# A change to a kernel

A Trainium2 kernel in raw Bass. Each change is traced through the code before it is run; then its result is given, and at the end why.

## The inputs

From the reference program:

~~~python
kernel_name = 'mk_cond_resid_d1_seqx_r2_bb4d94'
~~~

The reference program's inputs, by name, type and shape:

~~~text
x: float32 [64, 128, 512]
fside_16xSxS_0: float32 [16, 128, 128]
cond_64: float32 [64, 64]
mask_BxS_bk0: bool [64, 128]
L0_cond_g_in: float32 [512]
L0_cond_null_attn_bias: float32 [16]
L0_cond_Wq: float32 [512, 1024]
L0_cond_Wkv: float32 [512, 128]
L0_cond_Wo: float32 [1024, 512]
L0_cond_g_out: float32 [512]
~~~

## The kernel

This version passes the check below.

~~~python
from contextlib import ExitStack
import concourse.bass as bass
from concourse import mybir
F32 = mybir.dt.float32
F32R = mybir.dt.float32r
U8 = mybir.dt.uint8
ALU = mybir.AluOpType
ACT = mybir.ActivationFunctionType
P = 128
B, N, DIM = 64, 128, 512
H, DH = 16, 64
INNER = H * DH
EPS = 1e-5
SCALE = DH ** -0.5
MASKED = 1e38
KT = DIM // P
WP = 4
KX = 2
XT = KT // KX
OT = INNER // P
GB = 2
TOK = GB * N
GROUPS = B // GB
HC = 4
CB = H // HC
CG = GB * CB
PAIRS = GROUPS // 2
CP = 2 * CG
QT = INNER // P
LAG_SUM, LAG_T, LAG_PV, LAG_HEADS, LAG_O = 1, 2, 3, 4, 5
FRONT = {
    0: [("q", 6, 0), ("q", 7, 0)],
    1: [("x", 0, 1), ("x", 1, 1)],
    2: [("kv", 0, 1)],
    3: [("q", 0, 1)],
    4: [("q", 1, 1), ("v", 0, 1)],
    5: [("q", 2, 1)],
    6: [("q", 3, 1), ("q", 4, 1)],
    7: [("q", 5, 1)],
}
STEP_K_LO = 5
USE = {part[:2]: j for j, part in enumerate(sorted((part for parts in FRONT.values() for part in parts),
                                                   key=lambda part: -part[2]))}
USES = len(USE)
READ = {part: j for j, part in enumerate(part for part in USE if part[0] != "kv")}
READS = len(READ)
PROLOGUE = [(kind, i) for kind, i in USE if (kind, i, 0) not in FRONT[0]]
STEP_STATS, STEP_XN = 3, 4
STEP_MASK = CG - 1
STEP_OUT_STATS, STEP_OUT_NORM, STEP_OUT_ADD = 0, 1, 2
TAIL = CB + STEP_OUT_ADD + 1
def attention_block(nc, x, attn_bias, null_kv, mask, g_in, null_bias, wq, wkv, wo, g_out, out):
    x_pairs = x.rearrange("(q r) p d -> q p r d", r=2 * GB)
    out_pairs = out.rearrange("(q r) p d -> q p r d", r=2 * GB)
    mask_pairs = mask.rearrange("(q r) n -> q (r n)", r=2 * GB)
    with ExitStack() as ctx:
        def sb(name, shape, dt=F32):
            return ctx.enter_context(nc.sbuf_tensor(name, shape, dt))
        def psum(name, shape):
            return ctx.enter_context(nc.psum_tensor(name, shape, F32))
        def sem(name):
            return ctx.enter_context(nc.semaphore(name))
        small = sb("small", [P, 64])
        columns = iter(range(64))
        def cols(width, rows=P):
            first = [next(columns) for _ in range(width)][0]
            return small[0:rows, first:first + width]
        ident = sb("ident", [P, P])
        wq_hi, wq_lo = sb("wq_hi", [P, KT, INNER], F32R), sb("wq_lo", [P, KT, INNER], F32R)
        wkv_hi, wkv_lo = sb("wkv_hi", [P, KT, 2 * DH], F32R), sb("wkv_lo", [P, KT, 2 * DH], F32R)
        wo_hi, wo_lo = sb("wo_hi", [P, OT, DIM], F32R), sb("wo_lo", [P, OT, DIM], F32R)
        w_raw = sb("w_raw", [P, WP, KT * INNER // WP])
        bias_c = sb("bias_c", [P, H, N])
        nb_row = sb("nb_row", [P, H])
        gin_col = cols(KT)
        gout_row = sb("gout_row", [P, DIM])
        nk_col = cols(1, rows=DH)
        k_shift = cols(1, rows=DH)
        nv_col = cols(1)
        v_shift = cols(1)
        minus_one = cols(2)
        eps_col = cols(2)
        pow_col = cols(2)
        x_in = sb("x_in", [P, 2, GB, DIM])
        x_res = sb("x_res", [P, 2, GB, DIM])
        mask_u8 = sb("mask_u8", [P, 2, GB, N], U8)
        mask_add = sb("mask_add", [P, 2, GB, N])
        x_stats = sb("x_stats", [P, GB, 6])
        x_mv = sb("x_mv", [P, GB, 2])
        x_var = cols(GB)
        x_rstd = cols(GB)
        x_mr = cols(GB)
        x_shift = cols(GB)
        xn = sb("xn", [P, GB, DIM])
        xt_hi, xt_lo = sb("xt_hi", [P, KT, TOK], F32R), sb("xt_lo", [P, KT, TOK], F32R)
        k_raw = sb("k_raw", [DH, TOK])
        v_raw = sb("v_raw", [P, TOK])
        keys = sb("keys", [P, 2, GB, 2, N], F32R)
        v_hi, v_lo = sb("v_hi", [P, 2, GB, 3 * DH], F32R), sb("v_lo", [P, 2, GB, 3 * DH], F32R)
        q_sb = sb("q_sb", [P, 2, H, TOK], F32R)
        bias_b = sb("bias_b", [P, 2, HC, N])
        s_low = sb("s_low", [P, HC, N])
        logit = sb("logit", [P, 2, HC, N + 1])
        neg_max = sb("neg_max", [P, 2, HC])
        w_exp = sb("w_exp", [P, 2, HC, N + 1])
        w_sum = sb("w_sum", [P, 2, HC])
        w_inv = sb("w_inv", [P, 2, HC])
        w_nrm = sb("w_nrm", [P, 2, HC, N])
        wt_hi, wt_lo = sb("wt_hi", [P, 2, HC, N], F32R), sb("wt_lo", [P, 2, HC, N], F32R)
        o_hi, o_lo = sb("o_hi", [P, 2, 2, N], F32R), sb("o_lo", [P, 2, 2, N], F32R)
        y_stats = sb("y_stats", [P, 2, 6])
        y_mv = sb("y_mv", [P, 2, 2])
        y_var = cols(2)
        y_rstd = cols(2)
        y_shift = cols(2)
        y_nrm = sb("y_nrm", [P, 2, DIM])
        y_out = sb("y_out", [P, 2, DIM])
        ps_s = psum("ps_s", [P, HC, 2, N])
        ps_wt = psum("ps_wt", [P, HC, N])
        ps_pv = psum("ps_pv", [P, 2, N])
        ps_proj = [psum(f"ps_proj{i}", [P, 512]) for i in range(2)]
        ps_o = [psum(f"ps_o{i}", [P, DIM]) for i in range(2)]
        ld_const = sem("ld_const")
        ld_wkv = sem("ld_wkv")
        ld_wq, ld_wo = [sem(f"ld_wq{i}") for i in range(WP)], [sem(f"ld_wo{i}") for i in range(WP)]
        ld_bias = sem("ld_bias")
        ld_x = [sem(f"ld_x{i}") for i in range(2)]
        ld_mask = [sem(f"ld_mask{i}") for i in range(2)]
        x_copied = [sem(f"x_copied{i}") for i in range(2)]
        stored = [sem(f"stored{i}") for i in range(2)]
        ident_zero, ident_made = sem("ident_zero"), sem("ident_made")
        filled = sem("filled")
        waits_taken = sem("waits_taken")
        wkv_hi_made, wkv_lo_made = sem("wkv_hi_made"), sem("wkv_lo_made")
        wq_hi_made, wq_lo_made, wo_hi_made = sem("wq_hi_made"), sem("wq_lo_made"), sem("wo_hi_made")
        wo_lo_by_dve, wo_lo_by_pool = sem("wo_lo_by_dve"), sem("wo_lo_by_pool")
        shifts_made = sem("shifts_made")
        bias_shifted, bias_made = sem("bias_shifted"), sem("bias_made")
        mask_made = sem("mask_made")
        x_stat_made, x_mv_made, x_var_made = sem("x_stat_made"), sem("x_mv_made"), sem("x_var_made")
        x_rstd_made, x_mr_made, x_shift_made = sem("x_rstd_made"), sem("x_mr_made"), sem("x_shift_made")
        xn_made = sem("xn_made")
        proj_done = sem("proj_done")
        proj_read = sem("proj_read")
        xt_hi_made = sem("xt_hi_made")
        k_raw_made, v_raw_made = sem("k_raw_made"), sem("v_raw_made")
        k_hi_made, k_lo_made = sem("k_hi_made"), sem("k_lo_made")
        v_hi_made = sem("v_hi_made")
        q_hi_made = sem("q_hi_made")
        s_done, s_low_made, s_read = sem("s_done"), sem("s_low_made"), sem("s_read")
        bias_b_made = sem("bias_b_made")
        exp_made, inv_made, nrm_made = sem("exp_made"), sem("inv_made"), sem("nrm_made")
        wt_done, wt_hi_made, wt_lo_made = sem("wt_done"), sem("wt_hi_made"), sem("wt_lo_made")
        pv_done, o_hi_made, o_lo_made = sem("pv_done"), sem("o_hi_made"), sem("o_lo_made")
        o_done = sem("o_done")
        y_stat_made, y_mv_made, y_var_made, y_rstd_made, y_shift_made = (
            sem("y_stat_made"), sem("y_mv_made"), sem("y_var_made"), sem("y_rstd_made"), sem("y_shift_made"))
        y_nrm_made, y_g_made, y_out_made = sem("y_nrm_made"), sem("y_g_made"), sem("y_out_made")
        CONST_LOADS = 6
        wkv_raw = w_nrm[:, 0].rearrange("p h n -> p (h n)")
        def wq_piece(w, i):
            return w[:, :, INNER // WP * i:INNER // WP * (i + 1)]
        def wo_piece(w, i):
            return w[:, OT // WP * i:OT // WP * (i + 1)]
        def raw_piece(i, k):
            return w_raw[:, i].rearrange("p (k n) -> p k n", k=k)
        def wait(eng, s, value):
            if isinstance(value, int) and value <= 0:
                return
            eng.wait_ge(s, value)
        def apart(eng):
            eng.sem_inc(waits_taken, 1)
        def run_pairs(eng, body):
            body(0, True, False)
            with eng.Fori(1, PAIRS - 1) as p:
                body(p, False, False)
            body(PAIRS - 1, False, True)
        def steps(last):
            return range(CP + (TAIL if last else 0))
        def live(t, lag, first, last):
            return not (first and t < lag) and t - lag < CP
        def out_batch(p, t, step, first, last):
            back = t // CB - 2
            if t % CB != step or (first and back < 0) or (last and back >= 2 * GB):
                return None
            return 2 * GB * p + back, (t - 2 * CB) % CP
        def front_parts(p, t, first, last):
            if (first and t < 0) or t >= CP:
                return
            for kind, i, ahead in FRONT[t % CG]:
                if last and t // CG + ahead == 2:
                    continue
                yield 2 * p + t // CG + ahead, (t // CG + ahead) % 2, kind, i
        block = ctx.enter_context(nc.Block())
        @block.sync
        def _(sp):
            def copy_x(q, k):
                sp.wait_ge(ld_x[k], 16 * (q + 1))
                apart(sp)
                sp.dma_start(x_res[:, k], x_in[:, k]).then_inc(x_copied[k], 16)
            def reload_x(q, k):
                sp.wait_ge(x_copied[k], 16 * q)
                apart(sp)
                sp.wait_ge(xn_made, GB * (2 * q + k - 1))
                apart(sp)
                sp.wait_ge(mask_made, 2 * q + k - 1)
                apart(sp)
                load_x(q, k)
            def load_x(q, k):
                sp.dma_start(x_in[:, k], x_pairs[q, :, GB * k:GB * (k + 1), :]).then_inc(ld_x[k], 16)
                sp.dma_start(mask_u8[:, k].rearrange("p b n -> p (b n)"),
                             mask_pairs[q, TOK * k:TOK * (k + 1)].partition_broadcast(P)).then_inc(ld_mask[k], 16)
            load_x(0, 0)
            sp.dma_start(wkv_raw.rearrange("p (k n) -> p k n", k=KT),
                         wkv.rearrange("(k p) n -> p k n", p=P)).then_inc(ld_wkv, 16)
            sp.dma_start(gin_col[:], g_in.rearrange("(k p) -> p k", p=P),
                         allow_slow_non_contiguous=True).then_inc(ld_const, 16)
            sp.dma_start(nk_col[:], null_kv[0].rearrange("(d o) -> d o", o=1)).then_inc(ld_const, 16)
            for half in range(2):
                sp.dma_start(nv_col[DH * half:DH * (half + 1)],
                             null_kv[1].rearrange("(d o) -> d o", o=1)).then_inc(ld_const, 16)
            for i in range(WP):
                sp.dma_start(raw_piece(i, KT), wq_piece(wq.rearrange("(k p) n -> p k n", p=P), i)).then_inc(ld_wq[i], 16)
            sp.dma_start(nb_row[:], null_bias.partition_broadcast(P)).then_inc(ld_const, 16)
            sp.dma_start(gout_row[:], g_out.partition_broadcast(P)).then_inc(ld_const, 16)
            sp.dma_start(bias_c[:], attn_bias.rearrange("h i j -> i h j")).then_inc(ld_bias, 16)
            load_x(0, 1)
            for i in range(WP):
                sp.wait_ge(wq_lo_made, i + 1)
                sp.dma_start(raw_piece(i, OT // WP), wo_piece(wo.rearrange("(k p) n -> p k n", p=P), i)).then_inc(ld_wo[i], 16)
            for k in range(2):
                copy_x(0, k)
            for k in range(2):
                reload_x(1, k)
            def body(p, copies, loads):
                for k in range(2):
                    for b in range(GB):
                        sp.wait_ge(y_out_made, GB * (2 * p + k) + b + 1)
                        apart(sp)
                        sp.dma_start(out_pairs[p, :, GB * k + b, :], y_out[:, b]).then_inc(stored[b], 16)
                    if copies:
                        copy_x(p + 1, k)
                    if loads:
                        reload_x(p + 2, k)
            with sp.Fori(0, PAIRS - 2) as p:
                body(p, True, True)
            body(PAIRS - 2, True, False)
            body(PAIRS - 1, False, False)
            for b in range(GB):
                sp.wait_ge(stored[b], 16 * GROUPS)
        @block.tensor
        def _(pe):
            def scores(n, g, t):
                b, c, slot = t // CB % GB, t % CB, t // CG
                if b == 0:
                    wait(pe, proj_read, READS * g + READ["q", HC // 2 * (c + 1) - 1] + 1)
                    if c == 0:
                        wait(pe, k_lo_made, g + 1)
                for u in range(2):
                    wait(pe, s_read, 2 * n + u - 1)
                    for i in range(2):
                        h = HC * c + 2 * u + i
                        mm = pe.matmul(ps_s[:, 2 * u + i].rearrange("p a n -> p (a n)"), q_sb[:, slot, h, N * b:N * (b + 1)],
                                       keys[:, slot, b].rearrange("p a n -> p (a n)"), start=True, stop=True)
                    mm.then_inc(s_done, 1)
            def weights_t(n, t):
                s = t % 2
                wait(pe, nrm_made, n + 1)
                wait(pe, wt_lo_made, n)
                for i in range(HC):
                    mm = pe.transpose(ps_wt[:, i], w_nrm[:, s, i], ident[:])
                mm.then_inc(wt_done, 1)
            def values(n, g, t):
                b, s, slot = t // CB % GB, t % 2, t // CG % 2
                wait(pe, wt_lo_made, n + 1)
                wait(pe, o_lo_made, n)
                if t % CG == 0:
                    wait(pe, proj_read, READS * g + READ["v", 0] + 1)
                even, odd = slice(DH, 3 * DH), slice(0, 2 * DH)
                todo = [(v, w, par) for v, w in ((v_hi, wt_hi), (v_lo, wt_hi), (v_hi, wt_lo)) for par in range(2)]
                for j, (v, w, par) in enumerate(todo):
                    mm = pe.matmul(ps_pv[:], v[:, slot, b, odd if par else even], w[:, s, par::2],
                                   start=(j == 0), stop=(j == len(todo) - 1))
                mm.then_inc(pv_done, 1)
            def project_out(n, batch, t):
                b, c, s = t // CB % GB, t % CB, t % 2
                wait(pe, o_lo_made, n + 1)
                if c == 0:
                    wait(pe, y_nrm_made, batch - 1)
                todo = [(o, w, i) for i in range(2) for o, w in ((o_hi, wo_hi), (o_hi, wo_lo), (o_lo, wo_hi))]
                for j, (o, w, i) in enumerate(todo):
                    mm = pe.matmul(ps_o[b][:], o[:, s, i], w[:, 2 * c + i],
                                   start=(c == 0 and j == 0), stop=(c == CB - 1 and j == len(todo) - 1))
                mm.then_inc(o_done, 1)
            def project(ps, f, w_hi, w_lo, cols):
                todo = [(k, w, xt) for k in range(KT) for w, xt in ((w_hi, xt_hi), (w_lo, xt_hi), (w_hi, xt_lo))]
                for j, (k, w, xt) in enumerate(todo):
                    mm = pe.matmul(ps[:, 0:TOK], w[:, k, cols], xt[:, k], start=(j == 0), stop=(j == len(todo) - 1))
                return mm
            def front(f, kind, i):
                use = USE[kind, i]
                ps = ps_proj[use % 2]
                before, part = f + (use - 2) // USES, list(USE)[(use - 2) % USES]
                if part[0] == "kv":
                    wait(pe, v_raw_made, before + 1)
                else:
                    wait(pe, proj_read, READS * before + READ[part] + 1)
                if kind == "x":
                    if i == 0:
                        wait(pe, xn_made, GB * (f + 1))
                    for j in range(KX * GB):
                        k, b = KX * i + j // GB, j % GB
                        mm = pe.transpose(ps[:, N * j:N * (j + 1)], xn[:, b, P * k:P * (k + 1)], ident[:])
                elif kind == "kv":
                    wait(pe, proj_read, READS * f + XT)
                    mm = project(ps, f, wkv_hi, wkv_lo, slice(0, 2 * DH))
                elif kind == "v":
                    wait(pe, v_raw_made, f + 1)
                    apart(pe)
                    for b in range(GB):
                        mm = pe.transpose(ps[:, DH * b:DH * (b + 1)], v_raw[DH:P, N * b:N * (b + 1)], ident[DH:P, DH:P])
                else:
                    mm = project(ps, f, wq_hi, wq_lo, slice(P * i, P * (i + 1)))
                mm.then_inc(proj_done, 1)
            pe.wait_ge(ident_made, 1)
            for kind, i in PROLOGUE:
                if kind == "kv":
                    pe.wait_ge(wkv_lo_made, 1)
                if kind == "q":
                    pe.wait_ge(wq_lo_made, i * WP // QT + 1)
                front(0, kind, i)
            scores(0, 0, 0)
            def body(p, first, last):
                for t in steps(last):
                    n = CP * p + t
                    if live(t, LAG_T, first, last):
                        weights_t(n - LAG_T, t - LAG_T)
                    if first and t == LAG_O:
                        pe.wait_ge(wo_lo_by_dve, WP // 2)
                        pe.wait_ge(wo_lo_by_pool, WP // 2)
                    if live(t, LAG_O, first, last):
                        project_out(n - LAG_O, 2 * GB * p + (t - LAG_O) // CB, (t - LAG_O) % CP)
                    if t + 1 < CP + (not last):
                        scores(n + 1, 2 * p + (t + 1) // CG, (t + 1) % CP)
                    if live(t, LAG_PV, first, last):
                        values(n - LAG_PV, 2 * p + (t - LAG_PV) // CG, (t - LAG_PV) % CP)
                    for f, slot, kind, i in front_parts(p, t, first, last):
                        front(f, kind, i)
            run_pairs(pe, body)
        @block.vector
        def _(dve):
            def logits(n, g, t):
                b, c, s = t // CB % GB, t % CB, t % 2
                wait(dve, bias_b_made, n + 1)
                wait(dve, s_done, 2 * n + 2)
                wait(dve, s_read, 2 * n)
                nc.vector.tensor_tensor(s_low[:], ps_s[:, :, 1], bias_b[:, s], ALU.add).then_inc(s_low_made, 1)
                wait(dve, exp_made, n - 1)
                for u in range(2):
                    wait(dve, s_low_made, n + 1)
                    apart(dve)
                    for i in range(2):
                        j = 2 * u + i
                        ins = nc.vector.tensor_tensor_reduce(
                            logit[:, s, j, 0:N], ps_s[:, j, 0], s_low[:, j], -1.0, 0.0, ALU.add, ALU.min,
                            neg_max[:, s, j:j + 1])
                    ins.then_inc(s_read, 1)
            def inverse(n, t):
                s = t % 2
                wait(dve, exp_made, n + 1)
                wait(dve, nrm_made, n - 1)
                nc.vector.reciprocal(w_inv[:, s], w_sum[:, s]).then_inc(inv_made, 1)
            def weights_lo(n, t):
                s = t % 2
                wait(dve, wt_hi_made, n + 1)
                wait(dve, pv_done, n - 1)
                nc.vector.tensor_tensor(wt_lo[:, s], ps_wt[:], wt_hi[:, s].bitcast(F32),
                                        ALU.subtract).then_inc(wt_lo_made, 1)
            def heads_lo(n, t):
                s = t % 2
                wait(dve, o_hi_made, n + 1)
                wait(dve, o_done, n - 1)
                nc.vector.scalar_tensor_tensor(out=o_lo[:, s], in0=ps_pv[:], scalar=nv_col[:, 0:1],
                                               in1=o_hi[:, s].bitcast(F32), op0=ALU.add,
                                               op1=ALU.subtract).then_inc(o_lo_made, 1)
            def out_stats(batch, t):
                b = t // CB % GB
                wait(dve, o_done, CB * (batch + 1))
                wait(dve, y_mv_made, batch)
                nc.vector.bn_stats(y_stats[:, b], ps_o[b][:]).then_inc(y_stat_made, 1)
                wait(dve, y_stat_made, batch + 1)
                wait(dve, y_shift_made, batch - 1)
                apart(dve)
                nc.vector.bn_aggr(y_mv[:, b], y_stats[:, b]).then_inc(y_mv_made, 1)
            def x_stats_of(f, k):
                wait(dve, ld_x[k], 8 * (f - k) + 16)
                for b in range(GB):
                    wait(dve, x_mv_made, GB * f + b - 1)
                    nc.vector.bn_stats(x_stats[:, b], x_in[:, k, b]).then_inc(x_stat_made, 1)
                wait(dve, x_shift_made, f)
                for b in range(GB):
                    wait(dve, x_stat_made, GB * f + b + 1)
                    apart(dve)
                    nc.vector.bn_aggr(x_mv[:, b], x_stats[:, b]).then_inc(x_mv_made, 1)
            def mask_of(f, k):
                wait(dve, ld_mask[k], 8 * (f - k) + 16)
                wait(dve, bias_b_made, CG * (f - 1))
                nc.vector.tensor_scalar(mask_add[:, k], mask_u8[:, k], MASKED, -MASKED, ALU.mult,
                                        ALU.add).then_inc(mask_made, 1)
            def front(f, slot, kind, i):
                use = USE[kind, i]
                ps = ps_proj[use % 2]
                if kind == "x":
                    wait(dve, xt_hi_made, KT * f + KX * (i + 1))
                    for j in range(KX):
                        k = KX * i + j
                        ins = nc.vector.scalar_tensor_tensor(
                            out=xt_lo[:, k], in0=ps[:, TOK * j:TOK * (j + 1)], scalar=gin_col[:, k:k + 1],
                            in1=xt_hi[:, k].bitcast(F32), op0=ALU.mult, op1=ALU.subtract)
                    ins.then_inc(proj_read, 1)
                elif kind == "v":
                    wait(dve, v_hi_made, f + 1)
                    nc.vector.tensor_tensor(v_lo[:, slot, :, DH:2 * DH],
                                            ps[:, 0:GB * DH].rearrange("p (b d) -> p b d", b=GB),
                                            v_hi[:, slot, :, DH:2 * DH].bitcast(F32), ALU.subtract
                                            ).then_inc(proj_read, 1)
                else:
                    for half in range(2):
                        up, across = slice(DH * half, DH * (half + 1)), slice(DH * (1 - half), DH * (2 - half))
                        wait(dve, q_hi_made, 2 * QT * f + 2 * i + half + 1)
                        ins = nc.vector.tensor_tensor(q_sb[across, slot, 2 * i + half], ps[up, 0:TOK],
                                                      q_sb[up, slot, 2 * i + half].bitcast(F32), ALU.subtract)
                    ins.then_inc(proj_read, 1)
            def keys_lo(f, slot):
                wait(dve, k_hi_made, 2 * f + 2)
                for half in range(2):
                    ins = nc.vector.tensor_tensor(
                        keys[DH * half:DH * (half + 1), slot, :, 1], k_raw[:].rearrange("p (b n) -> p b n", b=GB),
                        keys[0:DH, slot, :, 0].bitcast(F32), ALU.subtract)
                ins.then_inc(k_lo_made, 1)
            for z in (v_hi, v_lo):
                nc.vector.memset(z[:, :, :, 0:DH].bitcast(F32), 0.0)
                nc.vector.memset(z[:, :, :, 2 * DH:3 * DH].bitcast(F32), 0.0)
            nc.vector.memset(eps_col[:], EPS)
            nc.vector.memset(pow_col[:], -0.5)
            nc.vector.memset(minus_one[:], -1.0)
            nc.vector.memset(logit[:, :, :, N:N + 1], 0.0).then_inc(filled, 1)
            x_stats_of(0, 0)
            dve.wait_ge(wkv_hi_made, 1)
            nc.vector.tensor_tensor(wkv_lo[:].rearrange("p k n -> p (k n)"), wkv_raw,
                                    wkv_hi[:].rearrange("p k n -> p (k n)").bitcast(F32),
                                    ALU.subtract).then_inc(wkv_lo_made, 1)
            dve.wait_ge(ld_const, 16 * CONST_LOADS)
            nc.vector.tensor_scalar(k_shift[:], nk_col[:], -SCALE, None, ALU.mult).then_inc(shifts_made, 1)
            nc.vector.tensor_scalar(v_shift[:], nv_col[:], -1.0, None, ALU.mult).then_inc(shifts_made, 1)
            mask_of(0, 0)
            def wq_low(i):
                dve.wait_ge(wq_hi_made, i + 1)
                nc.vector.tensor_tensor(wq_piece(wq_lo, i), raw_piece(i, KT), wq_piece(wq_hi, i).bitcast(F32),
                                        ALU.subtract).then_inc(wq_lo_made, 1)
            def wo_low(i):
                dve.wait_ge(wo_hi_made, i + 1)
                nc.vector.tensor_tensor(wo_piece(wo_lo, i), raw_piece(i, OT // WP), wo_piece(wo_hi, i).bitcast(F32),
                                        ALU.subtract).then_inc(wo_lo_by_dve, 1)
            def shift_bias():
                dve.wait_ge(ld_bias, 16)
                nc.vector.tensor_tensor(bias_c[:], bias_c[:], nb_row[:].unsqueeze(2).to_broadcast([P, H, N]),
                                        ALU.subtract).then_inc(bias_shifted, 1)
            between = {
                ("x", 1): lambda: (wq_low(0), wq_low(1)),
                ("kv", 0): lambda: (keys_lo(0, 0), wq_low(2), shift_bias()),
                ("q", 0): lambda: wq_low(3),
                ("q", 1): lambda: (x_stats_of(1, 1), mask_of(1, 1)),
                ("q", 3): lambda: wo_low(2),
                ("q", 4): lambda: wo_low(3),
            }
            for part in PROLOGUE:
                if part[0] != "kv":
                    front(0, 0, *part)
                if part in between:
                    between[part]()
            def body(p, first, last):
                for t in steps(last):
                    n = CP * p + t
                    if t < CP:
                        logits(n, 2 * p + t // CG, t)
                    if live(t, LAG_SUM, first, last):
                        inverse(n - LAG_SUM, t - LAG_SUM)
                    if live(t, LAG_HEADS, first, last):
                        heads_lo(n - LAG_HEADS, t - LAG_HEADS)
                    for f, slot, kind, i in front_parts(p, t - 1, first, last):
                        if kind != "kv":
                            front(f, slot, kind, i)
                    if live(t, LAG_T, first, last):
                        weights_lo(n - LAG_T, t - LAG_T)
                    if t < CP and t % CG == STEP_K_LO and not (last and t >= CG):
                        keys_lo(2 * p + t // CG + 1, (t // CG + 1) % 2)
                    if done := out_batch(p, t, STEP_OUT_STATS, first, last):
                        out_stats(*done)
                    if not last:
                        if t % CG == STEP_STATS:
                            x_stats_of(2 * p + t // CG + 2, t // CG)
                        if t % CG == STEP_MASK:
                            mask_of(2 * p + t // CG + 2, t // CG)
            run_pairs(dve, body)
        @block.scalar
        def _(act):
            def weights_hi(n, t):
                s = t % 2
                wait(act, wt_done, n + 1)
                wait(act, pv_done, n - 1)
                nc.scalar.copy(wt_hi[:, s], ps_wt[:]).then_inc(wt_hi_made, 1)
            def exponentials(n, t):
                s = t % 2
                wait(act, nrm_made, n - 1)
                wait(act, inv_made, n - 1)
                for j in range(HC):
                    if j % 2 == 0:
                        wait(act, s_read, 2 * n + j // 2 + 1)
                    ins = nc.scalar.activation(w_exp[:, s, j], logit[:, s, j], ACT.Exp, bias=neg_max[:, s, j:j + 1],
                                               scale=-1.0, accum_out=w_sum[:, s, j:j + 1])
                ins.then_inc(exp_made, 1)
            def heads_hi(n, t):
                s = t % 2
                wait(act, pv_done, n + 1)
                wait(act, o_done, n - 1)
                nc.scalar.activation(o_hi[:, s], ps_pv[:], ACT.Identity, bias=nv_col[:, 0:1]).then_inc(o_hi_made, 1)
            def out_norm(batch, t):
                b = t // CB % GB
                wait(act, y_shift_made, batch + 1)
                wait(act, y_out_made, batch - 1)
                nc.scalar.activation(y_nrm[:, b], ps_o[b][:], ACT.Identity, bias=y_shift[:, b:b + 1],
                                     scale=y_rstd[:, b:b + 1]).then_inc(y_nrm_made, 1)
            def x_norm(f, k):
                wait(act, x_shift_made, f + 1)
                wait(act, proj_done, USES * (f - 1) + XT)
                for b in range(GB):
                    nc.scalar.activation(xn[:, b], x_in[:, k, b], ACT.Identity, bias=x_shift[:, b:b + 1],
                                         scale=x_rstd[:, b:b + 1]).then_inc(xn_made, 1)
            def front(f, slot, kind, i):
                use = USE[kind, i]
                ps = ps_proj[use % 2]
                if kind == "x":
                    wait(act, proj_done, USES * f + use + 1)
                    for j in range(KX):
                        k = KX * i + j
                        nc.scalar.activation(xt_hi[:, k], ps[:, TOK * j:TOK * (j + 1)], ACT.Copy,
                                             scale=gin_col[:, k:k + 1]).then_inc(xt_hi_made, 1)
                elif kind == "kv":
                    wait(act, proj_done, USES * f + use + 1)
                    wait(act, k_lo_made, f)
                    nc.scalar.activation(k_raw[:], ps[0:DH, 0:TOK], ACT.Identity, bias=k_shift[:, 0:1],
                                         scale=SCALE).then_inc(k_raw_made, 1)
                    nc.scalar.activation(v_raw[DH:P, :], ps[DH:P, 0:TOK], ACT.Identity,
                                         bias=v_shift[DH:P, 0:1]).then_inc(v_raw_made, 1)
                    wait(act, k_raw_made, f + 1)
                    for half in range(2):
                        nc.scalar.copy(keys[DH * half:DH * (half + 1), slot, :, 0],
                                       k_raw[:].rearrange("p (b n) -> p b n", b=GB)).then_inc(k_hi_made, 1)
                elif kind == "v":
                    wait(act, proj_done, USES * f + use + 1)
                    nc.scalar.copy(v_hi[:, slot, :, DH:2 * DH],
                                   ps[:, 0:GB * DH].rearrange("p (b d) -> p b d", b=GB)).then_inc(v_hi_made, 1)
                else:
                    wait(act, proj_done, USES * f + use + 1)
                    for half in range(2):
                        up = slice(DH * half, DH * (half + 1))
                        nc.scalar.copy(q_sb[up, slot, 2 * i + half], ps[up, 0:TOK]).then_inc(q_hi_made, 1)
            act.wait_ge(ld_wkv, 16)
            nc.scalar.copy(wkv_hi[:].rearrange("p k n -> p (k n)"), wkv_raw).then_inc(wkv_hi_made, 1)
            x_norm(0, 0)
            act.wait_ge(ld_const, 16 * CONST_LOADS)
            act.wait_ge(filled, 1)
            def wq_high(i):
                act.wait_ge(ld_wq[i], 16)
                nc.scalar.copy(wq_piece(wq_hi, i), raw_piece(i, KT)).then_inc(wq_hi_made, 1)
            def wo_high(i):
                act.wait_ge(ld_wo[i], 16)
                nc.scalar.copy(wo_piece(wo_hi, i), raw_piece(i, OT // WP)).then_inc(wo_hi_made, 1)
            between = {
                ("x", 1): lambda: (wq_high(0), wq_high(1), act.wait_ge(shifts_made, 2)),
                ("kv", 0): lambda: wq_high(2),
                ("q", 0): lambda: wq_high(3),
                ("q", 1): lambda: wo_high(0),
                ("q", 2): lambda: (wo_high(1), wo_high(2)),
                ("q", 3): lambda: wo_high(3),
                ("q", 5): lambda: x_norm(1, 1),
            }
            for part in PROLOGUE:
                front(0, 0, *part)
                if part in between:
                    between[part]()
            def body(p, first, last):
                for t in steps(last):
                    n = CP * p + t
                    if live(t, LAG_HEADS, first, last):
                        heads_hi(n - LAG_HEADS, t - LAG_HEADS)
                    for f, slot, kind, i in front_parts(p, t - 1, first, last):
                        front(f, slot, kind, i)
                    if live(t, LAG_T, first, last):
                        weights_hi(n - LAG_T, t - LAG_T)
                    if done := out_batch(p, t, STEP_OUT_NORM, first, last):
                        out_norm(*done)
                    if t < CP:
                        exponentials(n, t)
                    if not last and t % CG == STEP_XN:
                        x_norm(2 * p + t // CG + 2, t // CG)
            run_pairs(act, body)
        @block.gpsimd
        def _(pool):
            def masked_bias(n, g, t):
                slot, b, c, s = t // CG % 2, t // CB % GB, t % CB, t % 2
                if t % CG == 0:
                    wait(pool, mask_made, g + 1)
                wait(pool, s_low_made, n - 1)
                nc.gpsimd.tensor_tensor(bias_b[:, s], bias_c[:, HC * c:HC * (c + 1)],
                                        mask_add[:, slot, b].unsqueeze(1).to_broadcast([P, HC, N]),
                                        ALU.add).then_inc(bias_b_made, 1)
            def normalize(n, t):
                s = t % 2
                wait(pool, inv_made, n + 1)
                wait(pool, wt_done, n - 1)
                nc.gpsimd.tensor_tensor(w_nrm[:, s], w_exp[:, s, :, 0:N],
                                        w_inv[:, s].unsqueeze(2).to_broadcast([P, HC, N]),
                                        ALU.mult).then_inc(nrm_made, 1)
            def x_rstd_of(f):
                wait(pool, x_mv_made, GB * (f + 1))
                wait(pool, x_rstd_made, f)
                nc.gpsimd.tensor_tensor(x_var[:], x_mv[:, :, 1], eps_col[:], ALU.add).then_inc(x_var_made, 1)
                wait(pool, x_var_made, f + 1)
                wait(pool, xn_made, GB * f)
                nc.gpsimd.tensor_tensor(x_rstd[:], x_var[:], pow_col[:], ALU.pow).then_inc(x_rstd_made, 1)
                wait(pool, x_rstd_made, f + 1)
                wait(pool, x_shift_made, f)
                nc.gpsimd.tensor_tensor(x_mr[:], x_mv[:, :, 0], x_rstd[:], ALU.mult).then_inc(x_mr_made, 1)
                wait(pool, x_mr_made, f + 1)
                nc.gpsimd.tensor_tensor(x_shift[:], x_mr[:], minus_one[:], ALU.mult).then_inc(x_shift_made, 1)
            def y_scale(batch, t):
                b = t // CB % GB
                c = slice(b, b + 1)
                wait(pool, y_mv_made, batch + 1)
                wait(pool, y_nrm_made, batch - 1)
                nc.gpsimd.tensor_tensor(y_var[:, c], y_mv[:, b, 1:2], eps_col[:, 0:1], ALU.add).then_inc(y_var_made, 1)
                wait(pool, y_var_made, batch + 1)
                nc.gpsimd.tensor_tensor(y_rstd[:, c], y_var[:, c], pow_col[:, 0:1], ALU.pow).then_inc(y_rstd_made, 1)
                wait(pool, y_rstd_made, batch + 1)
                apart(pool)
                nc.gpsimd.tensor_scalar(y_shift[:, c], y_mv[:, b, 0:1], -1.0, y_rstd[:, c], ALU.mult,
                                        ALU.mult).then_inc(y_shift_made, 1)
            def residual(batch, p, t):
                slot, b = t // CG % 2, t // CB % GB
                wait(pool, y_nrm_made, batch + 1)
                nc.gpsimd.tensor_tensor(y_nrm[:, b], y_nrm[:, b], gout_row[:], ALU.mult).then_inc(y_g_made, 1)
                wait(pool, y_g_made, batch + 1)
                if b == 0:
                    wait(pool, x_copied[slot], 16 * (p + 1))
                wait(pool, stored[b], stored_before(batch, b))
                nc.gpsimd.tensor_tensor(y_out[:, b], y_nrm[:, b], x_res[:, slot, b], ALU.add).then_inc(y_out_made, 1)
            def stored_before(batch, b):
                return 8 * (batch - b)
            nc.gpsimd.memset(ident[:], 0.0).then_inc(ident_zero, 1)
            pool.wait_ge(ident_zero, 1)
            nc.gpsimd.affine_select(out=ident[:], in_=ident[:], compare_op=ALU.not_equal, fill=1.0, base=0,
                                    pattern=[[-1, P]], channel_multiplier=1).then_inc(ident_made, 1)
            pool.wait_ge(filled, 1)
            x_rstd_of(0)
            pool.wait_ge(bias_shifted, 1)
            nc.gpsimd.affine_select(out=bias_c[:], in_=bias_c[:], compare_op=ALU.is_ge, fill=-MASKED, base=0,
                                    pattern=[[0, H], [-1, N]], channel_multiplier=1).then_inc(bias_made, 1)
            pool.wait_ge(bias_made, 1)
            masked_bias(0, 0, 0)
            for i in range(WP // 2):
                pool.wait_ge(wo_hi_made, i + 1)
                nc.gpsimd.tensor_tensor(wo_piece(wo_lo, i), raw_piece(i, OT // WP), wo_piece(wo_hi, i).bitcast(F32),
                                        ALU.subtract).then_inc(wo_lo_by_pool, 1)
                if i == 0:
                    x_rstd_of(1)
            def body(p, first, last):
                for t in steps(last):
                    n = CP * p + t
                    if live(t, LAG_SUM, first, last):
                        normalize(n - LAG_SUM, t - LAG_SUM)
                    if t < CP and not (last and t == CP - 1):
                        masked_bias(n + 1, 2 * p + (t + 1) // CG, (t + 1) % CP)
                    if not last and t % CG == STEP_STATS:
                        x_rstd_of(2 * p + t // CG + 2)
                    if done := out_batch(p, t, STEP_OUT_STATS, first, last):
                        y_scale(*done)
                    if done := out_batch(p, t, STEP_OUT_ADD, first, last):
                        residual(done[0], p + (t // CB - 2) // (2 * GB), done[1])
            run_pairs(pool, body)
_INS = ["x", "fside_16xSxS_0", "cond_64", "mask_BxS_bk0", "L0_cond_g_in", "L0_cond_null_attn_bias", "L0_cond_Wq",
        "L0_cond_Wkv", "L0_cond_Wo", "L0_cond_g_out"]
def kernel(**inputs):
    import numpy as _np
    import concourse.bacc as _bacc
    from concourse import mybir as _mybir
    from concourse.bass_utils import run_bass_kernel_spmd as _run
    nc = _bacc.Bacc("TRN2", target_bir_lowering=False, num_devices=1)
    arrays, args = {}, []
    for name in _INS:
        a = _np.ascontiguousarray(inputs[name])
        arrays[f"in_{name}_dram"] = a
        args.append(nc.dram_tensor(f"in_{name}_dram", a.shape, _mybir.dt.from_np(a.dtype), kind="ExternalInput").ap())
    out = nc.dram_tensor("out_dram", (B, N, DIM), F32, kind="ExternalOutput").ap()
    attention_block(nc, *args, out)
    r = _run(nc, [arrays], core_ids=[0])
    return r.results[0]["out_dram"]
~~~

## The check

Each version is built for the chip and then run in the instruction-level simulator with its race detector on. The run must end, and the outputs must be finite and agree with the reference within bounds. A version can fail by a data race, a semaphore race, a deadlock, NaN or inf, wrong values, a read of memory that it has not written, or a refusal by the build. The simulator fills memory that was never written with NaN and refuses most reads of bytes that still belong to an earlier tile. The race detector takes semaphore waits and drains, with what follows from them, as order. Queue order serves between TensorE's matmuls and transposes, except in the row-tile case below; on another engine it does not order a compute instruction's write after an earlier compute instruction's read, whatever the distance. It also counts as data races, when nothing orders them, two engines on one PSUM bank and 32-partition quadrant, reads included; two matmuls from different row tiles of one tiling mode into one bank and quadrant; and two Pool instructions in which different Q7 cores both read or both write the same 16 partitions, the cores being counted from each operand's start partition. A wait on an engine's compute instruction covers its earlier compute instructions. Most reads of SBUF or PSUM bytes last written under another tensor's name are refused, padding included.

## Change 1, to the kernel above

~~~diff
--- before.py
+++ after.py
@@ -45,9 +45,9 @@
 READ = {part: j for j, part in enumerate(part for part in USE if part[0] != "kv")}
 READS = len(READ)
 PROLOGUE = [(kind, i) for kind, i in USE if (kind, i, 0) not in FRONT[0]]
-STEP_STATS, STEP_XN = 3, 4
+STEP_STATS, STEP_XN = 3, 5
 STEP_MASK = CG - 1
-STEP_OUT_STATS, STEP_OUT_NORM, STEP_OUT_ADD = 0, 1, 2
+STEP_OUT_STATS, STEP_OUT_NORM, STEP_OUT_ADD = 0, 2, 3
 TAIL = CB + STEP_OUT_ADD + 1
 def attention_block(nc, x, attn_bias, null_kv, mask, g_in, null_bias, wq, wkv, wo, g_out, out):
     x_pairs = x.rearrange("(q r) p d -> q p r d", r=2 * GB)
@@ -93,7 +93,7 @@
         x_shift = cols(GB)
         xn = sb("xn", [P, GB, DIM])
         xt_hi, xt_lo = sb("xt_hi", [P, KT, TOK], F32R), sb("xt_lo", [P, KT, TOK], F32R)
-        k_raw = sb("k_raw", [DH, TOK])
+        k_raw = sb("k_raw", [P, TOK])
         v_raw = sb("v_raw", [P, TOK])
         keys = sb("keys", [P, 2, GB, 2, N], F32R)
         v_hi, v_lo = sb("v_hi", [P, 2, GB, 3 * DH], F32R), sb("v_lo", [P, 2, GB, 3 * DH], F32R)
@@ -349,12 +349,14 @@
             run_pairs(pe, body)
         @block.vector
         def _(dve):
-            def logits(n, g, t):
-                b, c, s = t // CB % GB, t % CB, t % 2
+            def scores_low(n, t):
+                s = t % 2
                 wait(dve, bias_b_made, n + 1)
                 wait(dve, s_done, 2 * n + 2)
                 wait(dve, s_read, 2 * n)
                 nc.vector.tensor_tensor(s_low[:], ps_s[:, :, 1], bias_b[:, s], ALU.add).then_inc(s_low_made, 1)
+            def logits(n, t):
+                s = t % 2
                 wait(dve, exp_made, n - 1)
                 for u in range(2):
                     wait(dve, s_low_made, n + 1)
@@ -388,6 +390,8 @@
                 wait(dve, o_done, CB * (batch + 1))
                 wait(dve, y_mv_made, batch)
                 nc.vector.bn_stats(y_stats[:, b], ps_o[b][:]).then_inc(y_stat_made, 1)
+            def out_mean_var(batch, t):
+                b = t // CB % GB
                 wait(dve, y_stat_made, batch + 1)
                 wait(dve, y_shift_made, batch - 1)
                 apart(dve)
@@ -397,6 +401,7 @@
                 for b in range(GB):
                     wait(dve, x_mv_made, GB * f + b - 1)
                     nc.vector.bn_stats(x_stats[:, b], x_in[:, k, b]).then_inc(x_stat_made, 1)
+            def x_mean_var_of(f):
                 wait(dve, x_shift_made, f)
                 for b in range(GB):
                     wait(dve, x_stat_made, GB * f + b + 1)
@@ -431,13 +436,6 @@
                         ins = nc.vector.tensor_tensor(q_sb[across, slot, 2 * i + half], ps[up, 0:TOK],
                                                       q_sb[up, slot, 2 * i + half].bitcast(F32), ALU.subtract)
                     ins.then_inc(proj_read, 1)
-            def keys_lo(f, slot):
-                wait(dve, k_hi_made, 2 * f + 2)
-                for half in range(2):
-                    ins = nc.vector.tensor_tensor(
-                        keys[DH * half:DH * (half + 1), slot, :, 1], k_raw[:].rearrange("p (b n) -> p b n", b=GB),
-                        keys[0:DH, slot, :, 0].bitcast(F32), ALU.subtract)
-                ins.then_inc(k_lo_made, 1)
             for z in (v_hi, v_lo):
                 nc.vector.memset(z[:, :, :, 0:DH].bitcast(F32), 0.0)
                 nc.vector.memset(z[:, :, :, 2 * DH:3 * DH].bitcast(F32), 0.0)
@@ -446,6 +444,7 @@
             nc.vector.memset(minus_one[:], -1.0)
             nc.vector.memset(logit[:, :, :, N:N + 1], 0.0).then_inc(filled, 1)
             x_stats_of(0, 0)
+            x_mean_var_of(0)
             dve.wait_ge(wkv_hi_made, 1)
             nc.vector.tensor_tensor(wkv_lo[:].rearrange("p k n -> p (k n)"), wkv_raw,
                                     wkv_hi[:].rearrange("p k n -> p (k n)").bitcast(F32),
@@ -468,9 +467,9 @@
                                         ALU.subtract).then_inc(bias_shifted, 1)
             between = {
                 ("x", 1): lambda: (wq_low(0), wq_low(1)),
-                ("kv", 0): lambda: (keys_lo(0, 0), wq_low(2), shift_bias()),
+                ("kv", 0): lambda: (wq_low(2), shift_bias()),
                 ("q", 0): lambda: wq_low(3),
-                ("q", 1): lambda: (x_stats_of(1, 1), mask_of(1, 1)),
+                ("q", 1): lambda: (x_stats_of(1, 1), x_mean_var_of(1), mask_of(1, 1)),
                 ("q", 3): lambda: wo_low(2),
                 ("q", 4): lambda: wo_low(3),
             }
@@ -483,9 +482,15 @@
                 for t in steps(last):
                     n = CP * p + t
                     if t < CP:
-                        logits(n, 2 * p + t // CG, t)
+                        scores_low(n, t)
                     if live(t, LAG_SUM, first, last):
                         inverse(n - LAG_SUM, t - LAG_SUM)
+                    if done := out_batch(p, t, STEP_OUT_STATS + 1, first, last):
+                        out_mean_var(*done)
+                    if not last and t % CG == STEP_STATS + 1:
+                        x_mean_var_of(2 * p + t // CG + 2)
+                    if t < CP:
+                        logits(n, t)
                     if live(t, LAG_HEADS, first, last):
                         heads_lo(n - LAG_HEADS, t - LAG_HEADS)
                     for f, slot, kind, i in front_parts(p, t - 1, first, last):
@@ -493,8 +498,6 @@
                             front(f, slot, kind, i)
                     if live(t, LAG_T, first, last):
                         weights_lo(n - LAG_T, t - LAG_T)
-                    if t < CP and t % CG == STEP_K_LO and not (last and t >= CG):
-                        keys_lo(2 * p + t // CG + 1, (t // CG + 1) % 2)
                     if done := out_batch(p, t, STEP_OUT_STATS, first, last):
                         out_stats(*done)
                     if not last:
@@ -549,14 +552,14 @@
                 elif kind == "kv":
                     wait(act, proj_done, USES * f + use + 1)
                     wait(act, k_lo_made, f)
-                    nc.scalar.activation(k_raw[:], ps[0:DH, 0:TOK], ACT.Identity, bias=k_shift[:, 0:1],
-                                         scale=SCALE).then_inc(k_raw_made, 1)
+                    for half in range(2):
+                        nc.scalar.activation(k_raw[DH * half:DH * (half + 1)], ps[0:DH, 0:TOK], ACT.Identity,
+                                             bias=k_shift[:, 0:1], scale=SCALE).then_inc(k_raw_made, 1)
                     nc.scalar.activation(v_raw[DH:P, :], ps[DH:P, 0:TOK], ACT.Identity,
                                          bias=v_shift[DH:P, 0:1]).then_inc(v_raw_made, 1)
-                    wait(act, k_raw_made, f + 1)
-                    for half in range(2):
-                        nc.scalar.copy(keys[DH * half:DH * (half + 1), slot, :, 0],
-                                       k_raw[:].rearrange("p (b n) -> p b n", b=GB)).then_inc(k_hi_made, 1)
+                    wait(act, k_raw_made, 2 * f + 2)
+                    nc.scalar.copy(keys[:, slot, :, 0],
+                                   k_raw[:].rearrange("p (b n) -> p b n", b=GB)).then_inc(k_hi_made, 1)
                 elif kind == "v":
                     wait(act, proj_done, USES * f + use + 1)
                     nc.scalar.copy(v_hi[:, slot, :, DH:2 * DH],
@@ -658,12 +661,17 @@
                 nc.gpsimd.tensor_tensor(y_out[:, b], y_nrm[:, b], x_res[:, slot, b], ALU.add).then_inc(y_out_made, 1)
             def stored_before(batch, b):
                 return 8 * (batch - b)
+            def keys_lo(f, slot):
+                wait(pool, k_hi_made, f + 1)
+                nc.gpsimd.tensor_tensor(keys[:, slot, :, 1], k_raw[:].rearrange("p (b n) -> p b n", b=GB),
+                                        keys[:, slot, :, 0].bitcast(F32), ALU.subtract).then_inc(k_lo_made, 1)
             nc.gpsimd.memset(ident[:], 0.0).then_inc(ident_zero, 1)
             pool.wait_ge(ident_zero, 1)
             nc.gpsimd.affine_select(out=ident[:], in_=ident[:], compare_op=ALU.not_equal, fill=1.0, base=0,
                                     pattern=[[-1, P]], channel_multiplier=1).then_inc(ident_made, 1)
             pool.wait_ge(filled, 1)
             x_rstd_of(0)
+            keys_lo(0, 0)
             pool.wait_ge(bias_shifted, 1)
             nc.gpsimd.affine_select(out=bias_c[:], in_=bias_c[:], compare_op=ALU.is_ge, fill=-MASKED, base=0,
                                     pattern=[[0, H], [-1, N]], channel_multiplier=1).then_inc(bias_made, 1)
@@ -682,9 +690,11 @@
                         normalize(n - LAG_SUM, t - LAG_SUM)
                     if t < CP and not (last and t == CP - 1):
                         masked_bias(n + 1, 2 * p + (t + 1) // CG, (t + 1) % CP)
-                    if not last and t % CG == STEP_STATS:
+                    if t < CP and t % CG == STEP_K_LO and not (last and t >= CG):
+                        keys_lo(2 * p + t // CG + 1, (t // CG + 1) % 2)
+                    if not last and t % CG == STEP_STATS + 1:
                         x_rstd_of(2 * p + t // CG + 2)
-                    if done := out_batch(p, t, STEP_OUT_STATS, first, last):
+                    if done := out_batch(p, t, STEP_OUT_STATS + 1, first, last):
                         y_scale(*done)
                     if done := out_batch(p, t, STEP_OUT_ADD, first, last):
                         residual(done[0], p + (t // CB - 2) // (2 * GB), done[1])
~~~

### Trace

1. Hunks in order.
 - `STEP_XN` 4→5, `STEP_OUT_NORM` 1→2, `STEP_OUT_ADD` 2→3, so `TAIL` goes from 7 to 8.
 - `k_raw` becomes [128, 256].
 - DVE: `logits` splits into `scores_low` and `logits`; `out_stats` into itself and `out_mean_var`; `x_stats_of` into itself and `x_mean_var_of`; `keys_lo` leaves.
 - DVE prologue: calls are rearranged.
 - DVE loop: order is now `scores_low`, `inverse`, `out_mean_var` (t%4==1), `x_mean_var_of` (t%8==4), `logits`, then the rest.
 - ACT `kv`: two `k_raw` writes (`k_raw_made` +2 per group) and one full `keys` hi copy (`k_hi_made` +1).
 - Pool: `keys_lo` is added in the prologue and at t%8==5; `x_rstd_of` moves to t%8==4 and `y_scale` to t%4==1.

2. Constants: CB=4, CG=8, CP=16, PAIRS=16, 32 groups, USES=12, READS=11. Does the tail reach the last residual? In the last body t runs to 16+8-1=23. Batch `back`=3 has t//4=5: stats t=20, mean 21, norm 22, add 23. All four are visited. In the first body `back < 0` skips t<8. Each split pair lies inside one body (0→1, 3→4, 11→12), so no half is lost at a loop boundary.

3. `k_raw` space: 256 fp32 = 1024 bytes per partition before and after, and a tile of fewer partitions reserves those bytes on all 128, so there is no growth. Rows 64–127 are new: who writes them? `k_raw[DH * half:DH * (half + 1)]` with half=1 does, from `ps[0:DH, 0:TOK]` with bias `k_shift` on rows 0–63. ACT moving 64 partitions from start 0 to start 64 is the shape that the removed `keys` copy already used. Both halves hold the same K values, so `keys` gets the same hi and lo in both halves as before.

4. `k_raw_made` counts: group 0 gives 2, group f gives 2f+2, and the wait is `2 * f + 2`. The full copy therefore follows both halves. Only ACT increments it, in order.

5. Overwriting `k_raw` for group f: readers are the ACT copy and the Pool subtraction of group f-1. ACT does `wait(act, k_lo_made, f)`. Pool's f-th increment comes after `wait(pool, k_hi_made, f + 1)` for group f-1, that is value f, so the ACT copy has also completed. Both reads are ordered by semaphores, not merely by queue order.

6. `keys` slot reuse: hi for group f overwrites group f-2. PE runs `kv` of f at step 2 of group f-1, after all scores of f-2 were issued; ACT waits on `proj_done`, and a wait on that later PE instruction covers the earlier matmuls. Pool's lo write follows `k_hi_made` and inherits this. Pool's read of hi in f-2 precedes `k_lo_made` f-1, which ACT's value f covers. `scores` waits for `k_lo_made` g+1, which now brings in Pool and, through it, ACT's hi.

7. Is Pool's instruction legal? Three SBUF operands, all 128 partitions from start 0, [2,128] free shape, fp32 inputs with an F32R output; `wo_lo` on Pool has the same dtypes. No PSUM is touched, which the Trainium skill's PSUM page forbids to GpSimd. Each Q7 core stays on its own 16 partitions, so its neighbours cause no cross-core overlap.

8. Removed DVE wait on `k_hi_made`: did the release of the `kv` PSUM bank depend on it? `q1` (use 4, same bank as use 2) waits for `v_raw_made`, whose ACT instruction comes after both `k_raw` reads. The bank is released correctly by that line alone.

9. Does Pool's prologue block? `keys_lo(0, 0)` needs ACT `kv`, which needs PE x and `kv`, then `xn` from `x_rstd_of(0)`, placed just before it. ACT's `shifts_made` 2 comes from DVE before its x fronts. DVE's `shift_bias` and `wq_low(2)` need nothing from Pool after this point. `scores(0,0,0)` then gets `k_lo_made` 1. No circle.

10. Does moving `inverse(n-1)` before `logits(n)` circle? It needs `exp_made` n, so `exponentials(n-1)`, whose `s_read` 2n comes from `logits(n-1)`. ACT step n-1 also needs PE `weights_t(n-3)`, at the start of PE step n-1, hence PE step n-2 complete. PE step n-2 needs DVE at most through step n-2: `scores(n-1)` needs `s_read` 2n-2, and its front parts need DVE fronts of step n-2 or earlier. At n=6: PE step 4's `v` waits for `q0` read in DVE step 4. The chain only descends.

11. `logits` internals: `s_low_made` n+1 orders the read of `s_low`, `exp_made` n-1 protects `logit` and `neg_max`, and `scores_low` retains `s_read` 2n. PE writes bank 0 of `ps_s` only after `s_read` 2n+1, which follows `scores_low` on DVE too, so no bank collision appears. The body of `logits` uses no `b`, `c` or `g`.

12. Output chain for batch B: stats at DVE 4B+8, mean and `y_scale` at 4B+9, norm at ACT 4B+10, add at Pool 4B+11. `ps_o` reuse by batch B+2 is at PE step 4B+13, waiting for `y_nrm_made` B+1. `y_stats` reuse waits for `y_mv_made` B; `y_mv` reuse waits for `y_shift_made` B-1. DVE and ACT reads of one `ps_o` bank are separated by `y_shift_made`. `y_nrm` and `y_out` keep `y_out_made` and `stored`.

13. Input chain for group f: stats t%8==3, mean and Pool scaling at 4, `xn` at 5. `x_stats` reuse waits for `x_mv_made` 2f+b-1; `x_mv` reuse waits for `x_shift_made` f; `x_rstd` and `x_shift` follow `xn_made` 2f. PE reads `xn` at step 1 of the next group. `reload_x` waits for `xn_made`, which follows the statistics. The output delay moves Pool's group residual to step 16p+8k+15, still ahead of the stats needing the reload at 16p+8k+19.

14. Last `keys_lo`: p=15, t=5 gives f=31, 32 in all; t=13 is excluded, as PE and ACT skip group 32.

15. Weighing: no fault was met. The riskiest new access is Pool's use of `k_raw` and `keys` between ACT and PE; `wait(pool, k_hi_made, f + 1)`, `wait(act, k_lo_made, f)` and `wait(pe, k_lo_made, g + 1)` close it. The forecast is a pass, with remaining doubt over a cycle in the reordered queues.

Verdict before the run: it passes the check (chance of passing: 90 in 100).

### Result

The version passed the check.

## Why change 1 passed

A near version failed with a data race:

~~~text
RaceCondition: Serialization hazard (Pool instruction with Q7 core 0 writing SBUF partitions 64-79 then Pool instruction with Q7 core 4 writing SBUF partitions 64-79): the earlier instruction is Pool instruction #13 and engine Pool is only synchronized with Pool instructions through #11 when the current instruction issues; two Q7 cores both reading, or both writing, the same 16 SBUF partitions at the same time can corrupt data and hang the Pool engine (seen on trn2 hardware). Make the Pool engine wait for the earlier instruction's completion before it issues the current one.
Earlier instruction:
[cut]
~~~

From that version to this one:

~~~diff
--- before.py
+++ after.py
@@ -94,5 +94,5 @@
         xn = sb("xn", [P, GB, DIM])
         xt_hi, xt_lo = sb("xt_hi", [P, KT, TOK], F32R), sb("xt_lo", [P, KT, TOK], F32R)
-        k_raw = sb("k_raw", [DH, TOK])
+        k_raw = sb("k_raw", [P, TOK])
         v_raw = sb("v_raw", [P, TOK])
         keys = sb("keys", [P, 2, GB, 2, N], F32R)
@@ -553,12 +553,12 @@
                     wait(act, proj_done, USES * f + use + 1)
                     wait(act, k_lo_made, f)
-                    nc.scalar.activation(k_raw[:], ps[0:DH, 0:TOK], ACT.Identity, bias=k_shift[:, 0:1],
-                                         scale=SCALE).then_inc(k_raw_made, 1)
+                    for half in range(2):
+                        nc.scalar.activation(k_raw[DH * half:DH * (half + 1)], ps[0:DH, 0:TOK], ACT.Identity,
+                                             bias=k_shift[:, 0:1], scale=SCALE).then_inc(k_raw_made, 1)
                     nc.scalar.activation(v_raw[DH:P, :], ps[DH:P, 0:TOK], ACT.Identity,
                                          bias=v_shift[DH:P, 0:1]).then_inc(v_raw_made, 1)
-                    wait(act, k_raw_made, f + 1)
-                    for half in range(2):
-                        nc.scalar.copy(keys[DH * half:DH * (half + 1), slot, :, 0],
-                                       k_raw[:].rearrange("p (b n) -> p b n", b=GB)).then_inc(k_hi_made, 1)
+                    wait(act, k_raw_made, 2 * f + 2)
+                    nc.scalar.copy(keys[:, slot, :, 0],
+                                   k_raw[:].rearrange("p (b n) -> p b n", b=GB)).then_inc(k_hi_made, 1)
                 elif kind == "v":
                     wait(act, proj_done, USES * f + use + 1)
@@ -663,10 +663,7 @@
                 return 8 * (batch - b)
             def keys_lo(f, slot):
-                wait(pool, k_hi_made, 2 * f + 2)
-                for half in range(2):
-                    ins = nc.gpsimd.tensor_tensor(
-                        keys[DH * half:DH * (half + 1), slot, :, 1], k_raw[:].rearrange("p (b n) -> p b n", b=GB),
-                        keys[0:DH, slot, :, 0].bitcast(F32), ALU.subtract)
-                ins.then_inc(k_lo_made, 1)
+                wait(pool, k_hi_made, f + 1)
+                nc.gpsimd.tensor_tensor(keys[:, slot, :, 1], k_raw[:].rearrange("p (b n) -> p b n", b=GB),
+                                        keys[:, slot, :, 0].bitcast(F32), ALU.subtract).then_inc(k_lo_made, 1)
             nc.gpsimd.memset(ident[:], 0.0).then_inc(ident_zero, 1)
             pool.wait_ge(ident_zero, 1)
~~~

The riskiest change is moving `keys_lo` to Pool. The near version ran it per half. With half=1 the output `keys[DH * half:DH * (half + 1), slot, :, 1]` starts at partition 64, and the Q7 cores are counted from the operand's start, so core 0 writes partitions 64-79.

The message's Pool instruction #13 can only be this one, since every other Pool output starts at partition 0. A later Pool instruction starting at partition 0 writes the same 16 partitions with core 4, while Pool is synchronized only through #11. The message is cut. The later one is likely the causal `affine_select` on `bias_c[:]`, before which `pool.wait_ge(bias_shifted, 1)` waits for DVE and not for `keys_lo`.

The deciding rule, from the check and the message, is that two cores writing the same 16 partitions need a completion wait or an explicit drain between them.

The passing version issues one `nc.gpsimd.tensor_tensor(keys[:, slot, :, 1], ...)`, whose operands all start at 0, so core k keeps partitions 16k to 16k+15, as in its neighbours. For that, `k_raw` needs rows 64-127, written by ACT's second half. `wait(act, k_raw_made, 2 * f + 2)` and `wait(pool, k_hi_made, f + 1)` order those writes before Pool's reads, and `wait(act, k_lo_made, f)` protects the next overwrite.

The trace in hindsight. The forecast was right. Step 7 decided it: all operands on 128 partitions from start 0, so each Q7 core keeps its own 16; the near version's message concerns exactly that. Steps 3 to 6 closed the widened buffer and its counts: 1024 bytes either way, `k_raw_made` 2f+2, `k_hi_made` f+1. Step 10 recounts correctly, but leaves the loop's `keys_lo` on Pool out of its cycle test; that call needs ACT's kv part from step 3 and runs at step 5. The pass settles the remaining doubt over a cycle in the reordered queues for the simulator; a chip run is not run.

To carry over. When work moves to Pool, compare the start partition of every operand with those of the neighbouring Pool instructions. A half-tile operand starting at 64 puts different Q7 cores on the same partitions as a neighbour's operand that starts at 0 and reaches those partitions; where both read or both write them, the two instructions need a completion wait or an explicit drain between them, while operands that all start at 0 raise no such conflict.
